# A change to a kernel

A Trainium2 kernel in raw Bass. Each change is traced through the code before it is run; then its result is given, and at the end why.

## The kernel

This version passes the check below. Parts that the changes do not touch are left out, as marked.

~~~python
import numpy as np
import concourse.bass as bass
# ... lines 3 to 8 stand in the diff
AX = mybir.AxisListType.X
P = 128
D = 128
J = 8
# ... lines 13 to 23 stand in the diff
RT = ((6, 17), (6,))
def program(nc, x, src, dst, ea, eps, We, be, W1, b1, bn_g, bn_b, bn_rm, bn_rv, W2, b2, ln_g, ln_b,
            Wm, Wself, out):
    N = x.shape[0]
    E = src.shape[0]
    G = -(-E // GE)
    PAIRS = G // 2
    assert G == 2 * PAIRS and N % (2 * CN) == 0
    DUP = G * GE - E
    CPAIRS = N // (2 * CN)
# ... lines 34 to 40 stand in the diff
        def sb(name, shape, dt=F32):
            return ctx.enter_context(nc.sbuf_tensor(name, shape, dt))
        def ps(name, shape):
            return ctx.enter_context(nc.psum_tensor(name, shape, F32))
        def sem(name):
            return ctx.enter_context(nc.semaphore(name))
        acc = sb("acc", [P, NPAD])
        iota = sb("iota", [P, NPAD])
        ident = sb("ident", [P, P])
# ... lines 50 to 62 left out
        rows = sb("rows", [P, 3, D])
        be_row = sb("be_row", [1, 3, D])
# ... lines 65 to 77 stand in the diff
        vmax = sb("vmax", [P, J])
        vmin = sb("vmin", [P, J])
        viol = sb("viol", [P, 4])
# ... lines 81 to 91 stand in the diff
        psM2 = ps("psM", [P, J, D])
# ... lines 93 to 99 stand in the diff
        s_wT = sem("s_wT")
        s_be = sem("s_be")
# ... lines 102 to 113 left out
        s_hot = sem("s_hot")
        s_seg = sem("s_seg")
        s_acc = sem("s_acc")
        s_chk = sem("s_chk")
        s_chkp = sem("s_chkp")
        s_flag = sem("s_flag")
# ... lines 120 to 126 left out
        g_z = [sem(f"g_z{l}") for l in range(2)]
        g_df = [sem(f"g_df{l}") for l in range(2)]
# ... lines 129 to 141 stand in the diff
        n_h1 = sem("n_h1")
        n_a1 = sem("n_a1")
        n_h2 = [sem(f"n_h2{l}") for l in range(2)]
        n_ch = [sem(f"n_ch{l}") for l in range(2)]
        n_sq = [sem(f"n_sq{l}") for l in range(2)]
        n_aT = sem("n_aT")
# ... lines 148 to 156 stand in the diff
        psN_node = psN[:, 0:TC, 0:NT]
        psM_node = psM2[0:NT, 0:TC, :]
        block = ctx.enter_context(nc.Block())
        def later(value):
            return not isinstance(value, int) or value > 0
        def edges(t, off):
            return t[bass.ds(off, GE)].rearrange("(p j) -> p j", j=J)
        def attrs(off):
            return ea[bass.ds(off, GE), :].rearrange("(p j) d -> p (j d)", j=J)
        def group_offset(i, b, last):
            return E - GE if last and b == 1 else i * (2 * GE) + b * GE
        def node_rows(t, c):
            return t[bass.ds(c * CN, CN), :].rearrange("(t p) d -> p t d", p=NT)
# ... lines 170 to 175 stand in the diff
            sp.dma_start(Ws_sb[:, :], Wself).then_inc(s_const, 16)
            for k, v in enumerate((b1, bn_g, bn_b, bn_rm, bn_rv)):
                sp.dma_start(cols[:, k:k + 1], v.rearrange("(p o) -> p o", o=1)).then_inc(s_const, 16)
            sp.dma_start(cols[:, 5:6], eps.rearrange("(a o) -> a o", o=1).broadcast_to([P, 1])).then_inc(s_const, 16)
            for k, v in enumerate((b2, ln_g, ln_b)):
                sp.dma_start(rows[:, k, :], v.rearrange("(o d) -> o d", o=1).broadcast_to([P, D])).then_inc(s_const, 16)
            sp.dma_start(be_row[:, 0, :], be.rearrange("(o d) -> o d", o=1)).then_inc(s_const, 16)
            sp.wait_ge(s_prep, 5)
            for k in range(3):
                sp.dma_start(be3[k:k + 1, :], be_part[0:1, k, :]).then_inc(s_be, 16)
            def load(i, b, last):
                off = group_offset(i, b, last)
# ... lines 188 to 195 stand in the diff
                    sp.wait_ge(s_tr[b], H * i)
                sp.dma_start(ea_sb[b][:, :, :].rearrange("p j d -> p (j d)"), attrs(off)).then_inc(s_ea[b], 16)
            for b in range(2):
                load(0, b, False)
            with sp.Fori(1, PAIRS - 1) as i:
                for b in range(2):
                    load(i, b, False)
            for b in range(2):
                load(PAIRS - 1, b, True)
            def general_loads(l, sp_off, g):
                if later(g * NW):
                    sp.wait_ge(g_acc[l], g * NW)
                sp.dma_start(srci[0][:, :], edges(src, sp_off)).then_inc(g_in[l], 16)
                sp.dma_start(dsti[0][:, :], edges(dst, sp_off)).then_inc(g_in[l], 16)
# ... lines 210 to 217 stand in the diff
                        general_loads(l, g * GE, g)
                    general_loads(l, E - GE, G - 1)
            general(0)
            def nodes(l, source, target):
                sp.wait_ge(s_done[l], 1)
                def step(i):
                    for b in range(2):
                        c = i * 2 + b
                        if later(16 * i):
                            sp.wait_ge(n_out[l][b], 16 * i)
                        sp.dma_start(xc[b][:, :, :], node_rows(source, c)).then_inc(n_x[l][b], 16)
                    for b in range(2):
                        c = i * 2 + b
                        sp.wait_ge(n_ch[l], c * CH[l] + CH[l])
                        sp.dma_start(node_rows(target, c), oc[b][:, :, :]).then_inc(n_out[l][b], 16)
                step(0)
                with sp.Fori(1, CPAIRS) as i:
                    step(i)
# ... lines 236 to 257 stand in the diff
        def _(pool):
# ... lines 259 to 270 stand in the diff
                for j in range(J):
                    pool.indirect_dma_start(rows_[:, j, :], None, table,
                                            bass.IndirectOffsetOnAxis(ap=idx[:, j:j + 1], axis=0)).then_inc(signal, 16)
            def group(i, b):
                pool.wait_ge(s_ix[b], 16 * i + 16)
                if later(H * i):
                    pool.wait_ge(s_pre[b], H * i)
                gather(x[:, :], srci[b], xg[b], s_xg[b])
            for b in range(2):
                group(0, b)
            with pool.Fori(1, PAIRS) as i:
# ... lines 282 to 289 stand in the diff
                        if later(g * NW):
                            pool.wait_ge(g_acc[l], g * NW)
                        gather(table, srci[0], xg[0], g_xg[l])
                    group(0)
# ... lines 294 to 327 stand in the diff
                for b in range(2):
                    group(i, b)
            act.wait_ge(s_flag, 1)
            v = act.value_load(flag[0:1, 0:1], min_val=0, max_val=1)
            with act.If(v == 1):
                def general_group(g):
                    for h in range(H):
                        act.wait_ge(g_tr, g * H + (h + 1))
# ... lines 336 to 346 left out
            def step(c):
# ... lines 348 to 352 left out
                for k in range(2):
                    act.wait_ge(n_ch[0], c * CH[0] + SQ[0][k])
                    nc.scalar.activation(z[:, 1, :, :], z[:, 0, :, :], ACT.Square).then_inc(n_sq[0], 1)
                    act.wait_ge(n_ch[0], c * CH[0] + RT[0][k])
                    nc.scalar.activation(st[:, 4, :], st[:, 3, :], ACT.Sqrt).then_inc(n_sq[0], 1)
# ... lines 358 to 363 stand in the diff
                    act.wait_ge(n_h2[1], c)
                nc.scalar.copy(aT[:, :, :], psN_node).then_inc(n_aT, 1)
                act.wait_ge(n_ch[1], c * CH[1] + SQ[1][0])
                nc.scalar.activation(z[:, 1, :, :], z[:, 0, :, :], ACT.Square).then_inc(n_sq[1], 1)
                act.wait_ge(n_ch[1], c * CH[1] + RT[1][0])
                nc.scalar.activation(st[:, 4, :], st[:, 3, :], ACT.Sqrt).then_inc(n_sq[1], 1)
            step(0)
            with act.Fori(1, 2 * CPAIRS) as c:
# ... lines 372 to 378 stand in the diff
            n = [0]
            def prep(ins):
                n[0] += 1
                ins.then_inc(s_prep, 1)
# ... lines 383 to 388 left out
            prep(nc.vector.tensor_scalar(one_eps[:, :], cols[:, 5:6], 1.0, None, ALU.add))
            prep(nc.vector.tensor_scalar(bn_t[:, 0:1], cols[:, 4:5], EPS, None, ALU.add))
            dve.wait_ge(s_bn, 1)
            prep(nc.vector.reciprocal(bn_t[:, 2:3], bn_t[:, 1:2]))
            prep(nc.vector.tensor_mul(bn_scale[:, :], bn_t[:, 2:3], cols[:, 1:2]))
# ... lines 394 to 405 stand in the diff
                return dve.value_load(idx[0:1, 0:1], min_val=0, max_val=N - 1)
            def masked(where, signal):
                nc.vector.tensor_mul(relm[:, 0, :], where, keep[:, :]).then_inc(signal, 1)
                dve.wait_ge(signal, 1)
# ... lines 410 to 415 stand in the diff
                base = base_of(dsti[b])
                if later(g):
                    dve.wait_ge(s_hot, g)
                nc.vector.tensor_scalar(rel[:, :], dsti[b][:, :], iota[:, bass.ds(base, 1)], None,
                                        ALU.subtract).then_inc(s_rel, 1)
                dve.wait_ge(s_rel, g * 3 + 1)
# ... lines 422 to 432 stand in the diff
                for h in range(H):
# ... lines 434 to 444 stand in the diff
                for b in range(2):
# ... lines 446 to 451 stand in the diff
                ins.then_inc(s_chk, 1)
                dve.wait_ge(s_chk, k[0])
            chk(nc.vector.tensor_reduce(viol[:, 0:1], vmax[:, :], axis=AX, op=ALU.max))
            chk(nc.vector.tensor_reduce(viol[:, 1:2], vmin[:, :], axis=AX, op=ALU.min))
# ... lines 456 to 462 stand in the diff
                dve.wait_ge(g_in[l], g * (48 - 16 * l) + (48 - 16 * l))
                if later(g * NW):
                    dve.wait_ge(g_acc[l], g * NW)
                nc.vector.tensor_copy(dstf[:, 0, :], dsti[0][:, :]).then_inc(g_df[l], 1)
                dve.wait_ge(g_df[l], g + 1)
                where = masked(dstf[:, 0, :], g_mask[l]) if last else dstf[:, 0, :]
                if l == 0:
                    dve.wait_ge(g_xg[l], g * (16 * J) + 16 * J)
                    if later(g * H):
                        dve.wait_ge(g_msg, g * H)
                    for h in range(H):
                        dve.wait_ge(g_mm, g * H + (h + 1))
                        nc.vector.tensor_add(pre[h][:, :, :], psM[h][:, :, :],
                                             xg[0][:, h * JH:(h + 1) * JH, :]).then_inc(g_pre, 1)
                dve.sem_inc(s_through, 1)
                with dve.Fori(0, NW) as w:
                    nc.vector.tensor_tensor(whot[:, :, :], where.unsqueeze(2).broadcast_to([P, J, WW]),
                                            iota[:, bass.ds(w * WW, WW)].unsqueeze(1).broadcast_to([P, J, WW]),
                                            ALU.is_equal).then_inc(g_hot[l], 1)
                    dve.wait_ge(g_seg[l], g * NW + w + 1)
                    nc.vector.tensor_add(acc[:, bass.ds(w * WW, WW)], acc[:, bass.ds(w * WW, WW)],
# ... lines 484 to 491 stand in the diff
                    general_group(l, 0, False)
                    with dve.Fori(1, G - 1) as g:
                        general_group(l, g, False)
                    general_group(l, G - 1, True)
                    dve.wait_ge(g_acc[l], G * NW)
# ... lines 497 to 502 stand in the diff
                    k[0] += 1
                    ins.then_inc(n_ch[l], 1)
                    dve.wait_ge(n_ch[l], c * CH[l] + k[0])
# ... lines 506 to 509 left out
            def norm(l, c, link, slot, which, result):
                link(nc.vector.tensor_reduce(st[:, 0, :], z[:, slot, :, :], axis=AX, op=ALU.add))
                link(nc.vector.tensor_scalar(st[:, 1, :], st[:, 0, :], 1.0 / D, None, ALU.mult))
                at = link(nc.vector.tensor_sub(z[:, 0, :, :], z[:, slot, :, :], per_row(1)))
# ... lines 514 to 516 left out
                at = link(nc.vector.tensor_scalar(st[:, 3, :], st[:, 2, :], 1.0 / D, EPS, ALU.mult, ALU.add))
# ... lines 518 to 523 left out
            def step(i):
                for b in range(2):
# ... lines 526 to 535 left out
                    if later(c * CH[0]):
                        dve.wait_ge(n_ch[0], c * CH[0])
# ... lines 538 to 542 left out
                    link(nc.vector.scalar_tensor_tensor(out=z[:, 3, :, :], in0=z[:, 2, :, :], scalar=0.0,
# ... lines 544 to 583 stand in the diff
                for b in range(2):
# ... lines 585 to 588 left out
                    nc.vector.tensor_copy(hT[:, :, :], acc[:, bass.ds(c * CN, CN)].rearrange(
                        "d (t n) -> d t n", t=TC)).then_inc(n_hT[1], 1)
                    dve.wait_ge(n_h2[1], c + 1)
                    if later(c * CH[1]):
                        dve.wait_ge(n_ch[1], c * CH[1])
# ... lines 594 to 596 left out
                    norm(1, c, link, 2, 0, oc[b][:, :, :])
            step(0)
            with dve.Fori(1, CPAIRS) as i:
                step(i)
# ... lines 601 to 612 stand in the diff
                        ins = nc.tensor.transpose(psT[h][:, j, :], ea_sb[b][:, h * JH + j, :], ident[:, :])
                    ins.then_inc(signal, 1)
            def project(h, signal):
                nc.tensor.matmul(psM[h][:, :, :], ones3[:, :], be3[:, :].unsqueeze(1).broadcast_to([3, JH, D]),
                                 start=True, stop=False)
                for j in range(JH):
                    ins = nc.tensor.matmul(psM[h][:, j, :], eaT[h][:, j, :], WeT[:, :], start=False,
                                           stop=j == JH - 1)
                ins.then_inc(signal, 1)
            def group(i, b):
                g = i * 2 + b
                pe.wait_ge(s_ea[b], 32 * i + 32)
# ... lines 625 to 635 stand in the diff
                for h in range(H):
                    pe.wait_ge(s_msg, g * 2 + (h + 1))
                    for j in range(JH):
                        ins = nc.tensor.matmul(psA[0][:, 0:W], msg[h][:, j, :], hot[:, h * JH + j, :],
                                               start=h + j == 0, stop=h * JH + j == J - 1)
                ins.then_inc(s_seg, 1)
            for b in range(2):
                group(0, b)
# ... lines 644 to 654 stand in the diff
                            pe.wait_ge(g_in[l], g * 48 + 48)
                            if later(g * H):
                                pe.wait_ge(g_eaT, g * H)
                            transpose_group(0, g_tr)
                            if later(g * H):
                                pe.wait_ge(g_pre, g * H)
                            for h in range(H):
                                pe.wait_ge(g_eaT, g * H + (h + 1))
# ... lines 663 to 667 left out
                        with pe.Fori(0, NW) as w:
                            pe.wait_ge(g_hot[l], g * NW + w + 1)
                            for j in range(J):
                                rows_ = msg[j // JH][:, j % JH, :] if l == 0 else xg[0][:, j, :]
                                ins = nc.tensor.matmul(psA[0][:, :], rows_, whot[:, j, :], start=j == 0,
# ... lines 673 to 678 left out
            def step(i):
                for b in range(2):
# ... lines 681 to 684 left out
                    for t in range(TC):
                        ins = nc.tensor.transpose(psN[:, t, 0:NT], xc[b][:, t, :], ident[0:NT, 0:NT])
# ... lines 687 to 690 left out
                    for t in range(TC):
                        ins = nc.tensor.matmul(psT2[:, t, 0:NT], W1T[:, :], hT[:, t, :], start=True, stop=True)
                    ins.then_inc(n_h1, 1)
                    pe.wait_ge(n_a1, c + 1)
                    if later(c * CH[0]):
                        pe.wait_ge(n_ch[0], c * CH[0])
                    for t in range(TC):
                        ins = nc.tensor.matmul(psM2[0:NT, t, :], aT[:, t, :], W2T[:, :], start=True, stop=True)
                    ins.then_inc(n_h2[0], 1)
# ... lines 700 to 720 stand in the diff
                    c = i * 2 + b
# ... lines 722 to 724 left out
                    for t in range(TC):
                        ins = nc.tensor.transpose(psN[:, t, 0:NT], xc[b][:, t, :], ident[0:NT, 0:NT])
                    ins.then_inc(n_xT[1], 1)
# ... lines 728 to 731 left out
                    for t in range(TC):
                        nc.tensor.matmul(psM2[0:NT, t, :], hT[:, t, :], Wm_sb[:, :], start=True, stop=False)
                        ins = nc.tensor.matmul(psM2[0:NT, t, :], aT[:, t, :], Ws_sb[:, :], start=False, stop=True)
# ... lines 735 to 757 left out
~~~

## The check

Each version is built for the chip and then run in the instruction-level simulator with its race detector on. The run must end, and the outputs must be finite and agree with the reference within bounds. A version can fail by a data race, a semaphore race, a deadlock, NaN or inf, wrong values, a read of memory that it has not written, or a refusal by the build. The simulator fills memory that was never written with NaN and refuses most reads of bytes that still belong to an earlier tile.

## Change 1, to the kernel above

~~~diff
--- before.py
+++ after.py
@@ -3,6 +3,7 @@
 from concourse import mybir
 F32 = mybir.dt.float32
 BF16 = mybir.dt.bfloat16
+F16 = mybir.dt.float16
 I32 = mybir.dt.int32
 ALU = mybir.AluOpType
 ACT = mybir.ActivationFunctionType
@@ -13,11 +14,21 @@
 H = 2
 JH = J // H
 GE = P * J
-W = 64
+W = 40
 WW = 512
 NT = 125
 TC = 5
 CN = NT * TC
+QN = 8
+QT = 4
+QG = 4
+HN = 50
+CB = HN * QN
+GW = QG * QN
+DG = 10
+HP = 10
+NP_ = HN // HP
+ROUND = 12582912.0
 EPS = 1e-5
 CH = (19, 8)
 SQ = ((4, 15), (4,))
@@ -34,7 +45,16 @@
     NW = -(-N // WW)
     NPAD = NW * WW
     assert NPAD >= N + W
+    KT = E // P
+    KREM = E - KT * P
+    KC = -(-(KT + 1) // P)
+    KPAD = KC * P
+    KFULL = KT // P
+    NQ = QG * G
+    DC = 10
+    assert HN * NT == N and DC * CN == N and DC * 2 * DG * GW >= N and NQ * QN >= N and KREM > 0
     x2_dram = nc.dram_tensor("x2_rows", (N, D), F32, kind="Internal").ap()
+    counts = nc.dram_tensor("counts", (G, P, HN * GW), F16, kind="Internal").ap()
     from contextlib import ExitStack
     ctx = ExitStack()
     with ctx:
@@ -65,13 +85,52 @@
         be_part = sb("be_part", [1, 3, D], BF16)
         be3 = sb("be3", [3, D], BF16)
         ones3 = sb("ones3", [3, P], BF16)
-        ea_sb = [sb(f"ea{b}", [P, J, D]) for b in range(2)]
+        reg = sb("reg", [P, 5760])
+        Rh = [reg[:, n * 800:(n + 1) * 800].bitcast(BF16).rearrange("p (t c) -> p t c", t=QT) for n in range(2)]
+        cbuf = [reg[:, 1600 + b * 800:2400 + b * 800].bitcast(F16).rearrange("p (t n) -> p t n", t=HN)
+                for b in range(2)]
+        Lh = [reg[:, 3200 + n * 256:3456 + n * 256].bitcast(BF16).rearrange("p (t c) -> p t c", t=QT)
+              for n in range(2)]
+        ea_sb = [reg[:, 3712 + b * 1024:4736 + b * 1024].rearrange("p (j d) -> p j d", j=J) for b in range(2)]
+        z = reg[0:NT, 0:2560].rearrange("p (s t d) -> p s t d", s=4, t=TC)
+        rest = reg[0:NT, 2560:3840].rearrange("p (s t d) -> p s t d", s=2, t=TC)
+        hT = reg[:, 3840:4465].rearrange("p (t n) -> p t n", t=TC)
+        aT = reg[:, 4480:5105].rearrange("p (t n) -> p t n", t=TC)
         srci = [sb(f"srci{b}", [P, J], I32) for b in range(2)]
         dsti = [sb(f"dsti{b}", [P, J], I32) for b in range(2)]
         xg = [sb(f"xg{b}", [P, J, D]) for b in range(2)]
-        eaT = [sb(f"eaT{h}", [P, JH, P]) for h in range(H)]
-        pre = [sb(f"pre{h}", [P, JH, D]) for h in range(H)]
-        msg = [sb(f"msg{h}", [P, JH, D]) for h in range(H)]
+        mix = sb("mix", [P, 9600])
+        parts = mix[0:NT, :].bitcast(BF16).rearrange("p (s t d) -> p s t d", s=3, t=HN)
+        lo_all = mix[:, 0:KPAD]
+        kk_all = mix[:, KPAD:2 * KPAD]
+        bq_all = mix[:, 2 * KPAD:3 * KPAD]
+        at = 3 * KPAD
+        eaT = [mix[:, at + h * 512:at + h * 512 + 512].rearrange("p (j e) -> p j e", j=JH) for h in range(H)]
+        at += 1024
+        pre = [mix[:, at + h * 512:at + h * 512 + 512].rearrange("p (j e) -> p j e", j=JH) for h in range(H)]
+        at += 1024
+        msg = [mix[:, at + h * 512:at + h * 512 + 512].rearrange("p (j e) -> p j e", j=JH) for h in range(H)]
+        assert at + 1024 <= 9600
+        big = sb("big", [P, 12800])
+        drow = big[:, 0:KPAD]
+        srow = big[:, KPAD:2 * KPAD]
+        drow_i, srow_i = drow.bitcast(I32), srow.bitcast(I32)
+        drow_f = big[:, 2 * KPAD:3 * KPAD]
+        srow_f = big[:, 3 * KPAD:4 * KPAD]
+        iota8 = big[:, 4 * KPAD:4 * KPAD + NQ]
+        below = big[:, 4 * KPAD + NQ:4 * KPAD + NQ + KC * NQ // 2].bitcast(BF16).rearrange("p (c q) -> p c q", c=KC)
+        assert 4 * KPAD + NQ + KC * NQ // 2 <= 12800
+        piece = [big[:, k * 1600:(k + 1) * 1600].bitcast(F16).rearrange("p (g t n) -> p g t n", g=DG, t=HP)
+                 for k in range(NP_)]
+        whot = big[:, 0:J * WW].rearrange("p (j w) -> p j w", j=J)
+        ones_col = sb("ones_col", [P, 1], BF16)
+        starts = sb("starts", [1, NQ], I32)
+        starts_f = sb("starts_f", [1, NQ])
+        tab = sb("tab", [P, CB], F16)
+        tab0 = sb("tab0", [P, P], F16)
+        key = [sb(f"key{n}", [P, 2, QT]) for n in range(2)]
+        found = sb("found", [P, QT])
+        fcol = sb("fcol", [P, 2])
         rel = sb("rel", [P, J])
         relm = sb("relm", [P, 2, J])
         hot = sb("hot", [P, J, W])
@@ -81,11 +140,7 @@
         flag_f = sb("flag_f", [1, 2])
         flag = sb("flag", [1, 1], I32)
         dstf = sb("dstf", [P, 2, J])
-        whot = sb("whot", [P, J, WW])
         xc = [sb(f"xc{b}", [NT, TC, D]) for b in range(2)]
-        hT = sb("hT", [P, TC, NT])
-        aT = sb("aT", [P, TC, NT])
-        z = sb("z", [NT, 4, TC, D])
         st = sb("st", [NT, 12, TC])
         oc = [sb(f"oc{b}", [NT, TC, D]) for b in range(2)]
         psT2 = ps("psT", [P, J, P])
@@ -93,7 +148,10 @@
         psT = [psT2[:, h * JH:(h + 1) * JH, :] for h in range(H)]
         psM = [psM2[:, h * JH:(h + 1) * JH, :] for h in range(H)]
         psA = [ps(f"psA{b}", [P, WW]) for b in range(2)]
-        psN = ps("psN", [P, 8, D])
+        psC2 = ps("psC", [P, 8, D])
+        psN = psC2
+        psC = [psC2[:, 4 * n:4 * n + 4, :].rearrange("p a b -> p (a b)")[:, 0:CB] for n in range(2)]
+        psS = [psM2[0:1, 4 * n:4 * n + 4, :].rearrange("p a b -> p (a b)")[:, 0:NQ // 2] for n in range(2)]
         s_const = sem("s_const")
         s_ioc = sem("s_ioc")
         s_prep = sem("s_prep")
@@ -129,13 +187,26 @@
         g_hot = [sem(f"g_hot{l}") for l in range(2)]
         g_seg = [sem(f"g_seg{l}") for l in range(2)]
         g_acc = [sem(f"g_acc{l}") for l in range(2)]
-        t_ix = [sem(f"t_ix{b}") for b in range(2)]
-        t_xg = [sem(f"t_xg{b}") for b in range(2)]
-        t_ld = sem("t_ld")
-        t_rel = sem("t_rel")
-        t_hot = sem("t_hot")
-        t_seg = [sem(f"t_seg{b}") for b in range(2)]
-        t_acc = sem("t_acc")
+        e_clr = sem("e_clr")
+        e_row = sem("e_row")
+        e_f = sem("e_f")
+        e_tr = sem("e_tr")
+        e_cp = sem("e_cp")
+        e_nm = sem("e_nm")
+        e_bl = sem("e_bl")
+        e_cnt = sem("e_cnt")
+        e_st = sem("e_st")
+        c_key = sem("c_key")
+        c_hot = sem("c_hot")
+        c_mm = sem("c_mm")
+        c_ev = sem("c_ev")
+        c_st = [sem(f"c_st{b}") for b in range(2)]
+        p_sp = sem("p_sp")
+        p_ld = [sem(f"p_ld{k}") for k in range(NP_)]
+        p_us = sem("p_us")
+        p_ev = sem("p_ev")
+        flag2 = sb("flag2", [1, 1], I32)
+        s_flag2 = sem("s_flag2")
         n_x = [[sem(f"n_x{l}{b}") for b in range(2)] for l in range(2)]
         n_xT = [sem(f"n_xT{l}") for l in range(2)]
         n_hT = [sem(f"n_hT{l}") for l in range(2)]
@@ -148,9 +219,7 @@
         n_out = [[sem(f"n_out{l}{b}") for b in range(2)] for l in range(2)]
         s_through = sem("s_through")
         s_acc0 = sem("s_acc0")
-        t_acc0 = sem("t_acc0")
         s_mask = sem("s_mask")
-        t_mask = sem("t_mask")
         g_mask = [sem(f"g_mask{l}") for l in range(2)]
         s_done = [sem(f"s_done{l}") for l in range(2)]
         psT_node = psT2[:, 0:TC, 0:NT]
@@ -170,6 +239,15 @@
         SMALL = 3 + 2 + 6 + 3 + 1
         @block.sync
         def _(sp):
+            sp.wait_ge(e_clr, 2)
+            cut = KFULL * P * P
+            for rows_i, t in ((drow_i, dst), (srow_i, src)):
+                sp.dma_start(rows_i[:, 0:KFULL * P].rearrange("p (c e) -> p c e", c=KFULL),
+                             t[0:cut].rearrange("(c p e) -> p c e", p=P, e=P)).then_inc(e_row, 16)
+                sp.dma_start(rows_i[0:KT - KFULL * P, KFULL * P:KPAD],
+                             t[cut:KT * P].rearrange("(p e) -> p e", e=P)).then_inc(e_row, 16)
+                sp.dma_start(rows_i[KT - KFULL * P:KT - KFULL * P + 1, KFULL * P:KFULL * P + KREM],
+                             t[KT * P:E].rearrange("(o e) -> o e", o=1)).then_inc(e_row, 16)
             for k, w in enumerate((We, W1, W2)):
                 sp.dma_start(wrow[:, k, :], w).then_inc(s_const, 16)
             sp.dma_start(Wm_sb[:, :], Wm).then_inc(s_const, 16)
@@ -188,8 +266,8 @@
                 if later(16 * J * i):
                     sp.wait_ge(s_xg[b], 16 * J * i)
                 sp.sem_inc(s_through, 1)
-                if later(2 * i):
-                    sp.wait_ge(s_acc, 2 * i)
+                if later(2 * i + b - 1):
+                    sp.wait_ge(s_acc, 2 * i + b - 1)
                 sp.dma_start(srci[b][:, :], edges(src, off)).then_inc(s_ix[b], 16)
                 sp.dma_start(dsti[b][:, :], edges(dst, off)).then_inc(s_ea[b], 16)
                 if later(H * i):
@@ -210,8 +288,8 @@
                 if l == 0:
                     sp.dma_start(ea_sb[0][:, :, :].rearrange("p j d -> p (j d)"), attrs(sp_off)).then_inc(g_in[l], 16)
             def general(l):
-                sp.wait_ge(s_flag, 1)
-                v = sp.value_load(flag[0:1, 0:1], min_val=0, max_val=1)
+                sp.wait_ge((s_flag, s_flag2)[l], 1)
+                v = sp.value_load((flag, flag2)[l][0:1, 0:1], min_val=0, max_val=1)
                 with sp.If(v == 1):
                     general_loads(l, 0, 0)
                     with sp.Fori(1, G - 1) as g:
@@ -236,22 +314,20 @@
                 for b in range(2):
                     sp.wait_ge(n_out[l][b], 16 * CPAIRS)
             nodes(0, x, x2_dram)
-            def load2(i, b, last):
-                off = group_offset(i, b, last)
-                if later(16 * J * i):
-                    sp.wait_ge(t_xg[b], 16 * J * i)
-                sp.sem_inc(s_through, 1)
-                if later(2 * i):
-                    sp.wait_ge(t_acc, 2 * i)
-                sp.dma_start(srci[b][:, :], edges(src, off)).then_inc(t_ix[b], 16)
-                sp.dma_start(dsti[b][:, :], edges(dst, off)).then_inc(t_ix[b], 16)
             for b in range(2):
-                load2(0, b, False)
-            with sp.Fori(1, PAIRS - 1) as i:
-                for b in range(2):
-                    load2(i, b, False)
-            for b in range(2):
-                load2(PAIRS - 1, b, True)
+                sp.wait_ge(c_st[b], 16 * PAIRS)
+            def dense_loads(c):
+                for h in range(2):
+                    for k in range(NP_):
+                        if later(c * (2 * NP_) + (h * NP_ + k - NP_ + 1)):
+                            sp.wait_ge(p_us, c * (2 * NP_) + (h * NP_ + k - NP_ + 1))
+                        sp.dma_start(piece[k][:, :, :, :],
+                                     counts[bass.ds(c * (2 * DG) + h * DG, DG), :, k * HP * GW:(k + 1) * HP * GW]
+                                     .rearrange("g p (t n) -> p g t n", t=HP)).then_inc(p_ld[k], 16)
+            dense_loads(0)
+            with sp.Fori(1, DC) as c:
+                dense_loads(c)
+            sp.wait_ge(p_ev, 2 * DC)
             general(1)
             nodes(1, x2_dram, out)
         @block.gpsimd
@@ -259,12 +335,19 @@
             pool.memset(ident[:, :], 0.0).then_inc(s_ioc, 1)
             pool.memset(keep[:, :], 1.0).then_inc(s_ioc, 1)
             pool.memset(ones3[:, :], 1.0).then_inc(s_ioc, 1)
-            pool.wait_ge(s_ioc, 3)
+            pool.memset(ones_col[:, :], 1.0).then_inc(s_ioc, 1)
+            pool.wait_ge(s_ioc, 4)
             pool.affine_select(out=ident[:, :], in_=ident[:, :], compare_op=ALU.not_equal, fill=1.0, base=0,
                                pattern=[[-1, P]], channel_multiplier=1).then_inc(s_ioc, 1)
             pool.affine_select(out=keep[:, :], in_=keep[:, :], compare_op=ALU.is_ge, fill=0.0, base=-DUP,
                                pattern=[[1, J]], channel_multiplier=J).then_inc(s_ioc, 1)
             pool.iota(iota[:, :], [[1, NPAD]], base=0, channel_multiplier=0,
+                      allow_small_or_imprecise_dtypes=True).then_inc(s_ioc, 1)
+            pool.iota(iota8, [[QN, NQ]], base=0, channel_multiplier=0,
+                      allow_small_or_imprecise_dtypes=True).then_inc(s_ioc, 1)
+            pool.iota(tab[:, :], [[1, CB]], base=1, channel_multiplier=0,
+                      allow_small_or_imprecise_dtypes=True).then_inc(s_ioc, 1)
+            pool.iota(tab0[:, :], [[1, P]], base=0, channel_multiplier=0,
                       allow_small_or_imprecise_dtypes=True).then_inc(s_ioc, 1)
             def gather(table, idx, rows_, signal):
                 pool.sem_inc(s_through, 1)
@@ -282,8 +365,8 @@
                 for b in range(2):
                     group(i, b)
             def general(l, table):
-                pool.wait_ge(s_flag, 1)
-                v = pool.value_load(flag[0:1, 0:1], min_val=0, max_val=1)
+                pool.wait_ge((s_flag, s_flag2)[l], 1)
+                v = pool.value_load((flag, flag2)[l][0:1, 0:1], min_val=0, max_val=1)
                 with pool.If(v == 1):
                     def group(g):
                         pool.wait_ge(g_in[l], g * (48 - 16 * l) + (48 - 16 * l))
@@ -294,34 +377,59 @@
                     with pool.Fori(1, G) as g:
                         group(g)
             general(0, x[:, :])
+            def split(i):
+                for b in range(2):
+                    c = i * 2 + b
+                    pool.wait_ge(n_ch[0], c * CH[0] + CH[0])
+                    part = [parts[:, k, bass.ds(c * TC, TC), :] for k in range(3)]
+                    pool.tensor_copy(part[0], oc[b][:, :, :]).then_inc(p_sp, 1)
+                    pool.wait_ge(p_sp, c * 5 + 1)
+                    pool.sem_inc(s_through, 1)
+                    pool.tensor_sub(rest[:, 0, :, :], oc[b][:, :, :], part[0]).then_inc(p_sp, 1)
+                    pool.wait_ge(p_sp, c * 5 + 2)
+                    pool.tensor_copy(part[1], rest[:, 0, :, :]).then_inc(p_sp, 1)
+                    pool.wait_ge(p_sp, c * 5 + 3)
+                    pool.sem_inc(s_through, 1)
+                    pool.tensor_sub(rest[:, 1, :, :], rest[:, 0, :, :], part[1]).then_inc(p_sp, 1)
+                    pool.wait_ge(p_sp, c * 5 + 4)
+                    pool.tensor_copy(part[2], rest[:, 1, :, :]).then_inc(p_sp, 1)
+            split(0)
+            with pool.Fori(1, CPAIRS) as i:
+                split(i)
             for b in range(2):
                 pool.wait_ge(n_out[0][b], 16 * CPAIRS)
-            def group2(i, b):
-                pool.wait_ge(t_ix[b], 32 * i + 32)
-                if later(i):
-                    pool.wait_ge(t_seg[b], i)
-                gather(x2_dram[:, :], srci[b], xg[b], t_xg[b])
-            for b in range(2):
-                group2(0, b)
-            with pool.Fori(1, PAIRS) as i:
-                for b in range(2):
-                    group2(i, b)
             general(1, x2_dram[:, :])
         @block.scalar
         def _(act):
             act.wait_ge(s_prep, 7)
             nc.scalar.activation(bn_t[:, 1:2], bn_t[:, 0:1], ACT.Sqrt).then_inc(s_bn, 1)
+            for n_, (out_, ps_) in enumerate(((srow[:, 0:J * P], psT2[:, :, :]),
+                                              (srow[:, J * P:KPAD], psC2[:, 0:KC - J, :]),
+                                              (drow[:, 0:J * P], psM2[:, :, :]),
+                                              (drow[:, J * P:KPAD], psT2[:, 0:KC - J, :]))):
+                act.wait_ge(e_tr, n_ + 1)
+                nc.scalar.copy(out_.rearrange("p (c e) -> p c e", e=P), ps_).then_inc(e_cp, 1)
             def group(i, b):
+                g = i * 2 + b
                 for h in range(H):
                     act.wait_ge(s_tr[b], H * i + h + 1)
                     if later(4 * i + 2 * b):
                         act.wait_ge(s_mm, 4 * i + 2 * b)
                     nc.scalar.copy(eaT[h][:, :, :], psT[h][:, :, :]).then_inc(s_eaT, 1)
+                if later(16 * i):
+                    act.wait_ge(c_st[b], 16 * i)
+                for q in range(QG):
+                    act.wait_ge(c_mm, g * QG + (q + 1))
+                    nc.scalar.copy(cbuf[b][:, :, q * QN:(q + 1) * QN],
+                                   psC[q % 2].rearrange("p (t n) -> p t n", t=HN)).then_inc(c_ev, 1)
                 for h in range(H):
                     act.wait_ge(s_pre[b], H * i + h + 1)
                     if later(2 * i + b):
                         act.wait_ge(s_seg, 2 * i + b)
                     nc.scalar.activation(msg[h][:, :, :], pre[h][:, :, :], ACT.Relu).then_inc(s_msg, 1)
+                act.wait_ge(c_ev, g * QG + QG)
+                act.dma_start(counts[bass.ds(g, 1), :, :].rearrange("g p f -> (g p) f"),
+                              cbuf[b][:, :, :].rearrange("p t n -> p (t n)")).then_inc(c_st[b], 16)
             for b in range(2):
                 group(0, b)
             with act.Fori(1, PAIRS) as i:
@@ -358,6 +466,14 @@
             step(0)
             with act.Fori(1, 2 * CPAIRS) as c:
                 step(c)
+            def dense(c):
+                for h in range(2):
+                    act.wait_ge(p_us, c * (2 * NP_) + NP_ * (h + 1))
+                    nc.scalar.copy(acc[:, bass.ds(c * (2 * DG * GW) + h * DG * GW, DG * GW)],
+                                   psA[h][:, 0:DG * GW]).then_inc(p_ev, 1)
+            dense(0)
+            with act.Fori(1, DC) as c:
+                dense(c)
             def step(c):
                 act.wait_ge(n_xT[1], c + 1)
                 if later(c):
@@ -372,7 +488,10 @@
                 step(c)
         @block.vector
         def _(dve):
+            nc.vector.memset(drow_i, -1).then_inc(e_clr, 1)
+            nc.vector.memset(srow_i, -1).then_inc(e_clr, 1)
             nc.vector.memset(acc[:, :], 0.0).then_inc(s_acc0, 1)
+            nc.vector.memset(found[:, :], 0.0).then_inc(s_acc0, 1)
             nc.vector.memset(vmax[:, :], 0.0).then_inc(s_acc0, 1)
             nc.vector.memset(vmin[:, :], 0.0).then_inc(s_acc0, 1)
             dve.wait_ge(s_const, 16 * SMALL)
@@ -394,12 +513,69 @@
             prep(nc.vector.tensor_sub(bn_t[:, 3:4], cols[:, 0:1], cols[:, 3:4]))
             prep(nc.vector.scalar_tensor_tensor(out=bn_bias[:, :], in0=bn_t[:, 3:4], scalar=bn_scale[:, :],
                                                 in1=cols[:, 2:3], op0=ALU.mult, op1=ALU.add))
-            dve.wait_ge(s_ioc, 6)
+            dve.wait_ge(s_ioc, 10)
             prep(nc.vector.tensor_scalar(keep1[:, :], keep[:, :], -1.0, None, ALU.add))
             dve.wait_ge(s_wT, 1)
             for k, t in enumerate((WeT, W1T, W2T)):
                 nc.vector.tensor_copy(t[:, :], psT[0][:, k, :]).then_inc(s_ready, 1)
-            dve.wait_ge(s_acc0, 3)
+            dve.wait_ge(s_acc0, 4)
+            dve.wait_ge(e_row, 96)
+            nc.vector.tensor_copy(srow_f, srow_i).then_inc(e_f, 1)
+            nc.vector.tensor_copy(drow_f, drow_i).then_inc(e_f, 1)
+            dve.wait_ge(e_f, 2)
+            dve.wait_ge(s_ioc, 10)
+            for c in range(KC):
+                nc.vector.tensor_scalar(below[:, c, :], iota8, drow_f[:, c * P:c * P + 1], None,
+                                        ALU.is_gt).then_inc(e_bl, 1)
+            m = [0]
+            def number(ins):
+                m[0] += 1
+                ins.then_inc(e_nm, 1)
+                dve.wait_ge(e_nm, m[0])
+            dve.wait_ge(e_cp, 2)
+            number(nc.vector.tensor_scalar(lo_all, srow, 1.0 / NT, 0.5 / NT - 0.5, ALU.mult, ALU.add))
+            number(nc.vector.tensor_scalar(kk_all, lo_all, ROUND, None, ALU.add))
+            number(nc.vector.tensor_scalar(kk_all, kk_all, -ROUND, None, ALU.add))
+            number(nc.vector.scalar_tensor_tensor(out=lo_all, in0=kk_all, scalar=-float(NT), in1=srow,
+                                                  op0=ALU.mult, op1=ALU.add))
+            dve.wait_ge(e_cp, 4)
+            number(nc.vector.tensor_scalar(srow, drow, 1.0 / QN, 0.5 / QN - 0.5, ALU.mult, ALU.add))
+            number(nc.vector.tensor_scalar(srow, srow, ROUND, None, ALU.add))
+            number(nc.vector.tensor_scalar(bq_all, srow, -ROUND, None, ALU.add))
+            number(nc.vector.scalar_tensor_tensor(out=drow, in0=bq_all, scalar=-float(QN), in1=drow,
+                                                  op0=ALU.mult, op1=ALU.add))
+            number(nc.vector.scalar_tensor_tensor(out=kk_all, in0=kk_all, scalar=float(QN), in1=drow,
+                                                  op0=ALU.mult, op1=ALU.add))
+            number(nc.vector.tensor_scalar(kk_all, kk_all, 1.0, None, ALU.add))
+            dve.wait_ge(e_cnt, 1)
+            for n_ in range(2):
+                nc.vector.tensor_scalar(starts_f[:, n_ * (NQ // 2):(n_ + 1) * (NQ // 2)], psS[n_],
+                                        -float(KPAD - KT), 0.0, ALU.add, ALU.max).then_inc(e_st, 1)
+            dve.wait_ge(e_st, 2)
+            nc.vector.tensor_scalar(starts[:, :], starts_f[:, :], float(KT + 1 - QT), None,
+                                    ALU.min).then_inc(e_st, 1)
+            dve.wait_ge(e_st, 3)
+            def block(g, q):
+                n_ = q % 2
+                dve.sem_inc(s_through, 1)
+                first = dve.value_load(starts[0:1, bass.ds(g * QG + q, 1)], min_val=0, max_val=KT + 1 - QT)
+                if later(g * QG + (q - 1)):
+                    dve.wait_ge(c_mm, g * QG + (q - 1))
+                    dve.wait_ge(c_hot, g * QG + (q - 1))
+                nc.vector.tensor_copy(key[n_][:, 0, :], lo_all[:, bass.ds(first, QT)]).then_inc(c_key, 1)
+                nc.vector.scalar_tensor_tensor(out=key[n_][:, 1, :], in0=bq_all[:, bass.ds(first, QT)],
+                                               scalar=iota[:, bass.ds(g * QG + q, 1)],
+                                               in1=kk_all[:, bass.ds(first, QT)],
+                                               op0=ALU.is_equal, op1=ALU.mult).then_inc(c_key, 1)
+                dve.wait_ge(c_key, g * (3 * QG) + (3 * q + 2))
+                nc.vector.scalar_tensor_tensor(out=found[:, :], in0=key[n_][:, 1, :], scalar=1.0, in1=found[:, :],
+                                               op0=ALU.min, op1=ALU.add).then_inc(c_key, 1)
+                for t in range(QT):
+                    nc.vector.tensor_scalar(Lh[n_][:, t, :], tab0[:, :], key[n_][:, 0, t:t + 1], None, ALU.is_equal)
+                    ins = nc.vector.tensor_scalar(Rh[n_][:, t, :], tab[:, :], key[n_][:, 1, t:t + 1], None,
+                                                  ALU.is_equal)
+                ins.then_inc(c_hot, 1)
+                dve.wait_ge(c_key, g * (3 * QG) + (3 * q + 3))
             hot_in1 = iota[:, 0:W].unsqueeze(1).broadcast_to([P, J, W])
             def base_of(idx):
                 dve.sem_inc(s_through, 1)
@@ -410,6 +586,13 @@
                 nc.vector.tensor_add(relm[:, 1, :], relm[:, 0, :], keep1[:, :]).then_inc(signal, 1)
                 dve.wait_ge(signal, 2)
                 return relm[:, 1, :]
+            def add(g, b):
+                base = base_of(dsti[b])
+                dve.wait_ge(s_seg, g + 1)
+                if later(g):
+                    dve.wait_ge(s_acc, g)
+                nc.vector.tensor_add(acc[:, bass.ds(base, W)], acc[:, bass.ds(base, W)],
+                                     psA[0][:, 0:W]).then_inc(s_acc, 1)
             def group(i, b, last):
                 g = i * 2 + b
                 dve.wait_ge(s_ea[b], 32 * i + 32)
@@ -422,11 +605,14 @@
                 nc.vector.tensor_tensor(vmax[:, :], vmax[:, :], rel[:, :], ALU.max).then_inc(s_rel, 1)
                 nc.vector.tensor_tensor(vmin[:, :], vmin[:, :], rel[:, :], ALU.min).then_inc(s_rel, 1)
                 dve.wait_ge(s_rel, g * 3 + 3)
-                where = masked(rel[:, :], s_mask) if last and b == 1 else rel[:, :]
-                if later(g):
-                    dve.wait_ge(s_seg, g)
-                nc.vector.tensor_tensor(hot[:, :, :], where.unsqueeze(2).broadcast_to([P, J, W]), hot_in1,
-                                        ALU.is_equal).then_inc(s_hot, 1)
+                for q in range(QG):
+                    block(g, q)
+                    if q == 1:
+                        if later(g):
+                            add(g - 1, 1 - b)
+                        where = masked(rel[:, :], s_mask) if last and b == 1 else rel[:, :]
+                        nc.vector.tensor_tensor(hot[:, :, :], where.unsqueeze(2).broadcast_to([P, J, W]), hot_in1,
+                                                ALU.is_equal).then_inc(s_hot, 1)
                 dve.wait_ge(s_xg[b], 16 * J * i + 16 * J)
                 if later(2 * g):
                     dve.wait_ge(s_msg, 2 * g)
@@ -434,11 +620,6 @@
                     dve.wait_ge(s_mm, g * 2 + (h + 1))
                     nc.vector.tensor_add(pre[h][:, :, :], psM[h][:, :, :],
                                          xg[b][:, h * JH:(h + 1) * JH, :]).then_inc(s_pre[b], 1)
-                dve.wait_ge(s_seg, g + 1)
-                if later(g):
-                    dve.wait_ge(s_acc, g)
-                nc.vector.tensor_add(acc[:, bass.ds(base, W)], acc[:, bass.ds(base, W)],
-                                     psA[0][:, 0:W]).then_inc(s_acc, 1)
             for b in range(2):
                 group(0, b, False)
             with dve.Fori(1, PAIRS - 1) as i:
@@ -446,6 +627,7 @@
                     group(i, b, False)
             for b in range(2):
                 group(PAIRS - 1, b, True)
+            add(G - 1, 1)
             k = [0]
             def chk(ins):
                 k[0] += 1
@@ -456,7 +638,10 @@
             chk(nc.vector.tensor_scalar(viol[:, 2:3], viol[:, 0:1], float(-(W - 1)), None, ALU.add))
             chk(nc.vector.tensor_scalar(viol[:, 3:4], viol[:, 1:2], -1.0, None, ALU.mult))
             chk(nc.vector.tensor_max(viol[:, 0:1], viol[:, 2:3], viol[:, 3:4]))
+            chk(nc.vector.tensor_reduce(fcol[:, 0:1], found[:, :], axis=AX, op=ALU.add))
             dve.wait_ge(s_chkp, 1)
+            chk(nc.vector.tensor_reduce(flag_f[:, 1:2], psA[1][0:1, P:2 * P], axis=AX, op=ALU.add))
+            nc.vector.tensor_scalar(flag2[:, :], flag_f[:, 1:2], float(E), None, ALU.not_equal).then_inc(s_flag2, 1)
             chk(nc.vector.tensor_reduce(flag_f[:, 0:1], psA[1][0:1, 0:P], axis=AX, op=ALU.max))
             nc.vector.tensor_scalar(flag[:, :], flag_f[:, 0:1], 0.0, None, ALU.is_gt).then_inc(s_flag, 1)
             def general_group(l, g, last):
@@ -484,8 +669,8 @@
                                          psA[0][:, :]).then_inc(g_acc[l], 1)
                     dve.wait_ge(g_acc[l], g * NW + w + 1)
             def general(l):
-                dve.wait_ge(s_flag, 1)
-                v = dve.value_load(flag[0:1, 0:1], min_val=0, max_val=1)
+                dve.wait_ge((s_flag, s_flag2)[l], 1)
+                v = dve.value_load((flag, flag2)[l][0:1, 0:1], min_val=0, max_val=1)
                 with dve.If(v == 1):
                     nc.vector.memset(acc[:, :], 0.0).then_inc(g_z[l], 1)
                     dve.wait_ge(g_z[l], 1)
@@ -497,6 +682,8 @@
             dve.wait_ge(s_acc, G)
             general(0)
             nc.vector.memset(st[:, 11, :], 0.0).then_inc(s_done[0], 1)
+            for b in range(2):
+                dve.wait_ge(c_st[b], 16 * PAIRS)
             def chain(l, c):
                 k = [0]
                 def link(ins):
@@ -544,40 +731,12 @@
                                                         in1=xc[b][:, :, :], op0=ALU.max, op1=ALU.add))
                     if later(16 * i):
                         dve.wait_ge(n_out[0][b], 16 * i)
+                        dve.wait_ge(p_sp, c * 5 - 5)
                     norm(0, c, link, 3, 1, oc[b][:, :, :])
             step(0)
             with dve.Fori(1, CPAIRS) as i:
                 step(i)
-            nc.vector.memset(acc[:, :], 0.0).then_inc(t_acc0, 1)
-            dve.wait_ge(t_acc0, 1)
-            def group2(i, b, last):
-                g = i * 2 + b
-                dve.wait_ge(t_ix[b], 32 * i + 32)
-                base = base_of(dsti[b])
-                if later(g):
-                    dve.wait_ge(t_hot, g)
-                nc.vector.tensor_scalar(rel[:, :], dsti[b][:, :], iota[:, bass.ds(base, 1)], None,
-                                        ALU.subtract).then_inc(t_rel, 1)
-                dve.wait_ge(t_rel, g + 1)
-                where = masked(rel[:, :], t_mask) if last and b == 1 else rel[:, :]
-                for bb, n_ in ((0, i + 1 if b else i), (1, i)):
-                    if later(n_):
-                        dve.wait_ge(t_seg[bb], n_)
-                nc.vector.tensor_tensor(hot[:, :, :], where.unsqueeze(2).broadcast_to([P, J, W]), hot_in1,
-                                        ALU.is_equal).then_inc(t_hot, 1)
-                dve.wait_ge(t_seg[b], i + 1)
-                if later(g):
-                    dve.wait_ge(t_acc, g)
-                nc.vector.tensor_add(acc[:, bass.ds(base, W)], acc[:, bass.ds(base, W)],
-                                     psA[0][:, 0:W]).then_inc(t_acc, 1)
-            for b in range(2):
-                group2(0, b, False)
-            with dve.Fori(1, PAIRS - 1) as i:
-                for b in range(2):
-                    group2(i, b, False)
-            for b in range(2):
-                group2(PAIRS - 1, b, True)
-            dve.wait_ge(t_acc, G)
+            dve.wait_ge(p_ev, 2 * DC)
             general(1)
             nc.vector.memset(st[:, 11, :], 0.0).then_inc(s_done[1], 1)
             def step(i):
@@ -601,12 +760,37 @@
         @block.tensor
         def _(pe):
             pe.wait_ge(s_const, 16 * SMALL)
-            pe.wait_ge(s_ioc, 6)
+            pe.wait_ge(s_ioc, 10)
             for k in range(3):
                 last_ = nc.tensor.transpose(psT[0][:, k, :], wrow[:, k, :], ident[:, :])
             last_.then_inc(s_wT, 1)
             pe.wait_ge(s_ready, 3)
+            pe.wait_ge(e_f, 2)
+            for n_, (in_, c0, out_) in enumerate(((srow_f, 0, psT2), (srow_f, J, psC2),
+                                                  (drow_f, 0, psM2), (drow_f, J, psT2))):
+                if n_ == 3:
+                    pe.wait_ge(e_cp, 1)
+                for c in range(c0, min(c0 + J, KC)):
+                    ins = nc.tensor.transpose(out_[:, c - c0, :], in_[:, c * P:(c + 1) * P], ident[:, :])
+                ins.then_inc(e_tr, 1)
+            pe.wait_ge(e_cp, 3)
+            pe.wait_ge(e_bl, KC)
+            for c in range(KC):
+                for n_ in range(2):
+                    ins = nc.tensor.matmul(psS[n_], ones_col[:, :], below[:, c, n_ * (NQ // 2):(n_ + 1) * (NQ // 2)],
+                                           start=c == 0, stop=c == KC - 1)
+            ins.then_inc(e_cnt, 1)
+            pe.wait_ge(e_cp, 4)
+            pe.wait_ge(e_st, 2)
             pe.wait_ge(s_be, 48)
+            def block(g, q):
+                pe.wait_ge(c_hot, g * QG + (q + 1))
+                if later(g * QG + (q - 1)):
+                    pe.wait_ge(c_ev, g * QG + (q - 1))
+                for t in range(QT):
+                    ins = nc.tensor.matmul(psC[q % 2], Lh[q % 2][:, t, :], Rh[q % 2][:, t, :], start=t == 0,
+                                           stop=t == QT - 1)
+                ins.then_inc(c_mm, 1)
             def transpose_group(b, signal):
                 for h in range(H):
                     for j in range(JH):
@@ -625,11 +809,14 @@
                 if later(2 * g):
                     pe.wait_ge(s_eaT, 2 * g)
                 transpose_group(b, s_tr[b])
+                block(g, 0)
                 if later(H * (i + b)):
                     pe.wait_ge(s_pre[1 - b], H * (i + b))
                 for h in range(H):
                     pe.wait_ge(s_eaT, g * 2 + (h + 1))
                     project(h, s_mm)
+                for q in range(1, QG):
+                    block(g, q)
                 pe.wait_ge(s_hot, g + 1)
                 if later(g):
                     pe.wait_ge(s_acc, g)
@@ -644,11 +831,12 @@
             with pe.Fori(1, PAIRS) as i:
                 for b in range(2):
                     group(i, b)
-            pe.wait_ge(s_chk, 5)
+            pe.wait_ge(s_chk, 6)
+            nc.tensor.matmul(psA[1][0:1, P:2 * P], fcol[:, 0:1], ident[:, :], start=True, stop=True)
             nc.tensor.matmul(psA[1][0:1, 0:P], viol[:, 0:1], ident[:, :], start=True, stop=True).then_inc(s_chkp, 1)
             def general(l):
-                pe.wait_ge(s_flag, 1)
-                v = pe.value_load(flag[0:1, 0:1], min_val=0, max_val=1)
+                pe.wait_ge((s_flag, s_flag2)[l], 1)
+                v = pe.value_load((flag, flag2)[l][0:1, 0:1], min_val=0, max_val=1)
                 with pe.If(v == 1):
                     def group(g):
                         if l == 0:
@@ -700,21 +888,23 @@
             step(0)
             with pe.Fori(1, CPAIRS) as i:
                 step(i)
-            def group2(i, b):
-                g = i * 2 + b
-                pe.wait_ge(t_hot, g + 1)
-                pe.wait_ge(t_xg[b], 16 * J * i + 16 * J)
-                if later(g):
-                    pe.wait_ge(t_acc, g)
-                for j in range(J):
-                    ins = nc.tensor.matmul(psA[0][:, 0:W], xg[b][:, j, :], hot[:, j, :], start=j == 0,
-                                           stop=j == J - 1)
-                ins.then_inc(t_seg[b], 1)
-            for b in range(2):
-                group2(0, b)
-            with pe.Fori(1, PAIRS) as i:
-                for b in range(2):
-                    group2(i, b)
+            def dense(c):
+                for h in range(2):
+                    if later(c * 2 + (h - 1)):
+                        pe.wait_ge(p_ev, c * 2 + (h - 1))
+                    for k in range(NP_):
+                        pe.wait_ge(p_ld[k], c * 32 + 16 * (h + 1))
+                        for t in range(HP):
+                            for part in range(3):
+                                ins = nc.tensor.matmul(
+                                    psA[h][:, 0:DG * GW].rearrange("p (g n) -> p g n", g=DG),
+                                    parts[:, part, k * HP + t, :], piece[k][0:NT, :, t, :],
+                                    start=k + t + part == 0, stop=k * HP + t == HN - 1 and part == 2)
+                        ins.then_inc(p_us, 1)
+            pe.wait_ge(p_sp, 5 * DC)
+            dense(0)
+            with pe.Fori(1, DC) as c:
+                dense(c)
             general(1)
             def step(i):
                 for b in range(2):
~~~

### Trace

1. The diff in order.
- Constants: W 64→40; QN, QT, QG, HN, GW, DG, HP, NP_, DC; DRAM `counts` (G, P, 1600) F16.
- Views in `reg`, `mix` and `big` replace ea_sb, eaT, pre, msg, z, hT, aT, whot. New: tab, tab0, key, found, starts, flag2, and psC in psN's banks.
- Semaphores e_*, c_*, p_* and s_flag2 replace t_*.
- SP: edge-row loads, a new s_acc wait, `dense_loads`. Pool: iotas and `split`. ACT: transposed copies, cbuf evacuation, count store, `dense`. DVE: numbering, `block`, delayed `add`, second flag. PE: transposes, start counts, `block`, `dense`.

2. Sizes. `HN * NT == N` gives N = 6250, NW = 13, NPAD = 6656, CPAIRS = 5. E is not printed. `NQ * QN >= N` needs G ≥ 196. If KPAD = 1664 and NQ is near 800, `big` needs 6656 + 800 + 5200 = 12656 ≤ 12800, and `mix` needs 4992 + 3072 = 8064 ≤ 9600. PSUM: psT 2, psM 2, psA 2, psC 2 = 8 banks. SBUF: acc and iota 53248 bytes, reg 23040, mix 38400, big 51200, xg 8192, xc and oc 10240. That is 184320, and the small tensors add roughly 20 KB, below about 208 KiB.

3. Are the padded edge rows written? DVE memsets both int views to -1 (e_clr 2), and SP waits for that. Six DMAs make e_row 96, the value DVE awaits. KC = KFULL+1, so `KFULL * P:KPAD` is 128 wide. Every byte has a writer.

4. Setup PSUM reuse. The srow transposes go to psT2 and psC2 after s_ready 3, and the fourth set reuses psT2 after e_cp 1. The two psS halves start 512 fp32 apart, so their open groups sit in separate banks, as the Trainium skill's PSUM page requires. Pool increments s_ioc 4 + 2 + 4 = 10, which matches both waits.

5. Start values. The count includes KPAD-KT-1 padding rows, because -1 < 8q. Subtracting KPAD-KT leaves the real rows below the boundary minus one, clamped to 0..KT+1-QT. The ROUND steps give floor. Source -1 becomes lo 124; destination -1 becomes bq -1, which matches no q. A matched key is 8k+d+1, within 1..400, exact in F16; an unmatched key 0 matches nothing in tab.

6. Block slots. Block (g,0) rewrites key[0], Lh[0] and Rh[0], last used by (g-1,2), index 4g-2. DVE waits c_mm ≥ 4g-1, which covers it. PE waits c_ev ≥ 4g-1 before rewriting psC[0]. At (0,2) both need 1. In the last group, (G-1,3) needs 4G-2. c_key rises by 3 per block, and both waits see all issued increments. The update of found is awaited before the next one.

7. Does the delayed `add` deadlock? In group g, DVE performs add(g-1) after block 1. It needs s_seg ≥ g, which PE gave at the end of group g-1 after project, blocks 1..3, s_hot g and s_acc g-1. All those precede it on DVE. PE's seg for group g needs s_acc ≥ g, supplied by that add. For g = 1, seg 0 needs only hot 0 and msg 0. The final add(G-1,1) follows the loop. The circle does not close.

8. The changed load wait. Group 2i in slot 0 replaces group 2i-2: s_acc ≥ 2i-1 covers add(2i-2). Slot 1 awaits 2i, covering add(2i-1). `hot` lost its own s_seg wait, but add(g-1) waits s_seg ≥ g immediately before the write.

9. ACT evacuates cbuf[b] after c_st[b] ≥ 16i and stores it after c_ev ≥ 4g+4. A later write cannot meet the DMA still reading. Each store fills all 128 partitions of counts[g].

10. Overlays. z (0..2560) and rest (2560..3840) cover Rh, cbuf, Lh and part of ea_sb. DVE waits for both full c_st counts before chunks. hT (3840..4465) and aT (4480..5105) cover ea_sb after the PE transposes. parts needs 3·50·128 = 19200 bf16, exactly 9600 words; its first write follows n_ch[0], after s_acc G and general(0), so eaT, pre and msg are dead.

11. `split` makes 5 increments per chunk, 50 in total. Each Pool read waits for its preceding write, as the GPSIMD page requires across cores. DVE rewrites oc[b] at p_sp ≥ 5c-5, exactly when chunk c-2 is finished.

12. Dense ring. Load m waits p_us ≥ m-4; piece k's previous use is m-5. At m = 5 it needs 1; at m = 99 it needs 95. Before a second load on p_ld[k], PE has consumed the first at its full 16. psA[h] reuse waits p_ev ≥ 2c+h-1. At c=9, h=1 that is 18. acc is overwritten only after p_sp 50, hence after the layer-0 hT reads.

13. Dense indices. parts index 5c+t is node/125, matching k; count column 8q+d matches destination order. Ten groups by 32 make 320 columns, inside one bank. acc ends at 6400 ≤ 6656. bf16 stationary against fp16 moving: the Trainium skill does not say this pair is refused.

14. Does `counts[bass.ds(c * (2 * DG) + h * DG, DG)]` stay inside? The last slice is 190..199, while the tensor has G rows. G = 196 or 198 would pass the printed asserts yet read past the end; G ≥ 200 is sound. E decides, and its value is left out. This remains an open risk, not an established failure.

15. Flags. PE waits s_chk 6, matching six chk operations. Two matmuls use disjoint columns of psA[1]; the increment is on the later one. flag2 is written before s_flag2. The found total is compared with E below 2^24. general(1) starts after p_ev 20, so whot cannot meet a piece in use.

16. Every traced ordering closes. The riskiest access is the last count slice, whose bound depends on the unseen E. Among races, the riskiest is the early dsti reload, closed by `sp.wait_ge(s_acc, 2 * i + b - 1)`. The forecast is a pass, with an out-of-bounds read as the main alternative.

Verdict before the run: it passes the check (chance of passing: 69 in 100).

### Result

The version passed the check.

## Why change 1 passed

A near version deadlocked:

~~~text
DeadlockException: Deadlock detected!
simulate(): machine quiescent with 21 timeline(s) still parked — deadlock:
  core 0 I-1166: parked on SemWait { wait: SyncWait { sync_type: semaphore, id: 105, ant_name: Some("s_bn"), wait_mode: sem_ge_imm, wait_value: Some(1), wait_reg: None }, receive_overhead_ns: 7 }
  core 0 I-3406: parked on SemWait { wait: SyncWait { sync_type: semaphore, id: 106, ant_name: Some("s_ready"), wait_mode: sem_ge_imm, wait_value: Some(3), wait_reg: None }, receive_overhead_ns: 12 }
[cut]
~~~

From that version to this one:

~~~diff
--- before.py
+++ after.py
@@ -402,4 +402,6 @@
         @block.scalar
         def _(act):
+            act.wait_ge(s_prep, 7)
+            nc.scalar.activation(bn_t[:, 1:2], bn_t[:, 0:1], ACT.Sqrt).then_inc(s_bn, 1)
             for n_, (out_, ps_) in enumerate(((srow[:, 0:J * P], psT2[:, :, :]),
                                               (srow[:, J * P:KPAD], psC2[:, 0:KC - J, :]),
@@ -408,6 +410,4 @@
                 act.wait_ge(e_tr, n_ + 1)
                 nc.scalar.copy(out_.rearrange("p (c e) -> p c e", e=P), ps_).then_inc(e_cp, 1)
-            act.wait_ge(s_prep, 7)
-            nc.scalar.activation(bn_t[:, 1:2], bn_t[:, 0:1], ACT.Sqrt).then_inc(s_bn, 1)
             def group(i, b):
                 g = i * 2 + b
~~~

The place that could most easily have broken is the start-up handshake between ACT, DVE and PE. DVE waits `dve.wait_ge(s_bn, 1)` before it reaches the three copies that increment `s_ready`. PE waits `pe.wait_ge(s_ready, 3)` before the row transposes that increment `e_tr`. The new ACT copies wait `act.wait_ge(e_tr, n_ + 1)`.

In the near version those copies stood before the `Sqrt` that increments `s_bn`. That makes a circle: ACT needs `e_tr`, which needs `s_ready`, which needs `s_bn`, which only ACT's later instruction gives. The message shows waits on `s_bn` value 1 and `s_ready` value 3; these are likely DVE and PE. ACT's own wait on `e_tr` is not in the uncut part.

This version puts `act.wait_ge(s_prep, 7)` and the `Sqrt` first, so `s_bn` depends only on DVE's earlier preparation. Some of those `prep` lines are left out. DVE then reaches `s_ready`, PE transposes, and the copies follow.

The deciding rule comes from code and message: an engine's stream must issue the increment that others need before it waits on what they produce afterwards. The other orders hold as well: the delayed `add`, the `c_mm`/`c_ev` slots and the piece ring each have a covering wait.

On a chip. No chip run of this version is shown, and a pass in the simulator leaves that open.

The trace in hindsight. The forecast was right, but no step followed ACT's opening lines. Step 4 took "after s_ready 3" as given and did not ask what releases it. Steps 6 to 12 close the steady-state risks.

Step 4, "matches both waits": three printed waits ask `s_ioc` for 10, two on DVE and one on PE; all are met.

Step 7, "seg 0 needs only hot 0 and msg 0": PE must first pass blocks 0 to 3 of group 0, so also `c_hot` 4 and `c_ev` 2, besides `project`. All precede `add(0, 0)`, so its conclusion stands.

Step 14 rested on the left-out E, and matching values do not settle it: slices from 196 on feed only `acc` columns from 6272, past N = 6250, which the node stage never reads. The pass shows that neither the build nor the simulator refused the access. Step 2's sizes also assumed E, and its remainder of SBUF was estimated; the build accepted the space.

To carry over. When a change adds waits at the head of one engine's stream, follow each start-up semaphore back through every engine and check that no increment stands behind a wait that depends on it.
